# A change to a kernel

A Trainium2 kernel in raw Bass. Each change is traced through the code before it is run; then its result is given, and at the end why.

## The inputs

The reference program's inputs, by name, type and shape:

~~~text
x: float32 [64, 128, 512]
ctx_2048: float32 [64, 128, 512]
L0_attn_Wq: float32 [512, 512]
L0_attn_bq: float32 [512]
L0_attn_Wk: float32 [512, 512]
L0_attn_bk: float32 [512]
L0_attn_Wv: float32 [512, 512]
L0_attn_bv: float32 [512]
L0_attn_Wo: float32 [512, 512]
L0_attn_bo: float32 [512]
L0_xattn_Wi: float32 [1536, 16]
L0_xattn_bi: float32 [16]
L0_xattn_Wf: float32 [1536, 16]
L0_xattn_bf: float32 [16]
L0_xattn_ln_scale: float32 [512]
L0_ffn_select_weight: float32 [8, 512, 8]
L0_ffn_select_mean_diff: float32 [8, 512]
L0_ffn_imp_center: float32 [8]
L0_ffn_imp_slope: float32 [8]
L0_ffn_lora_update: float32 [8, 512, 8]
L0_ffn_lora_degen: float32 [8, 512, 8]
L0_ffn_bias_w: float32 [8, 512]
L0_ffn_debias_w: float32 [8, 512]
~~~

## The kernel

This version passes the check below. Parts that the changes do not touch are left out, as marked.

~~~python
from collections import namedtuple
from contextlib import ExitStack
import concourse.bass as bass
from concourse import mybir
ALU = mybir.AluOpType
# ... lines 6 to 11 stand in the diff
E = 512
CH = E // P
H = 16
D = E // H
HD = D + 1
G = 16
GW = 32 + H
NX = 8
NR = 8
NW = 2 * NX * NR + NX
NL = NX * NR + NX
LN_EPS = 1e-5
# ... lines 24 to 30 stand in the diff
        self.k, self.regs, self.dma, self.u = k, regs, dma, u
    def older(self, n):
        return Tile(self.k - n, self.regs, self.dma, self.u)
    def parity(self):
        return self.k % 2
    def real(self):
        return self.regs is not None or 0 <= self.k < NT
    def index(self):
        return self.k if self.u is None else self.u * 2 + self.k
def upto(tile, back=0):
    if tile.regs is None:
        return min(max(tile.k + 1 - back, 0), NT)
    return tile.regs[tile.k + 1 - back]
def upto_quarter(tile, j):
    if tile.regs is None:
        return 4 * tile.k + j + 1
    return tile.regs[("quarter", 4 * tile.k + j + 1)]
def landed(tile, pieces):
    if tile.dma is None:
        return 16 * pieces * (tile.k // 2 + 1)
    return tile.dma[(pieces, tile.k // 2 + 1)]
def stored(tile):
    return 16 * tile.k if tile.dma is None else tile.dma[("out", tile.k)]
def bass_decoder(nc, x, ctx, wq, wk, wv, wo, bqkv, bo, rope, ident, mask_l, mask_r, head_rows,
                 w_gate, b_gate, ln_scale, w_expert, debias, degen, expert_rows, out):
    with ExitStack() as stack:
        def sb(name, shape, dt=F32):
# ... lines 58 to 67 stand in the diff
        bo_sb = sb("bo_sb", [P, E])
        rope_sb = sb("rope_sb", [P, 4, D])
        id_sb = sb("id_sb", [P, P])
        mask_l_sb = sb("mask_l_sb", [P, P], BF16)
# ... lines 72 to 76 left out
        lns_sb = sb("lns_sb", [P, E])
# ... lines 78 to 81 left out
        degen_sb = sb("degen_sb", [NL, E])
        xrow_sb = sb("xrow_sb", [P, 3, NX])
        eps_ln = sb("eps_ln", [P, 1])
        half_neg = sb("half_neg", [P, H])
        zeros = sb("zeros", [H, P])
# ... lines 87 to 95 stand in the diff
        VG = [sb(f"VG{i}", [P, CH, P]) for i in range(2)]
        neg_max = sb("neg_max", [P, G])
        ex = sb("ex", [P, G, P])
# ... lines 99 to 105 stand in the diff
        ve1 = sb("ve1", [P, 1])
        rs1 = sb("rs1", [P, 1])
        x1 = [sb(f"x1_{i}", [P, E]) for i in range(2)]
        cb = [sb(f"cb{i}", [P, E]) for i in range(2)]
        c1 = [sb(f"c1_{i}", [P, H, HD]) for i in range(2)]
# ... lines 111 to 120 left out
        FM = sb("FM", [H, P])
        m_rest = sb("m_rest", [H, P])
        m_mid = sb("m_mid", [H, P], BF16)
        Mp = sb("Mp", [80, P], BF16)
# ... lines 125 to 131 stand in the diff
        h_rec = sb("h_rec", [P, H])
        hn = sb("hn", [P, H, D])
        h_sum = sb("h_sum", [P, H])
        cen = sb("cen", [P, H, D])
        cen2 = sb("cen2", [P, H, D])
# ... lines 137 to 143 stand in the diff
        mv2 = sb("mv2", [P, 2])
        ve2 = sb("ve2", [P, 1])
        rs2 = sb("rs2", [P, 1])
        x2 = [sb(f"x2_{i}", [P, E]) for i in range(2)]
# ... lines 148 to 168 left out
        y3 = sb("y3", [P, E])
        st3 = sb("st3", [P, 6])
        mv3 = sb("mv3", [P, 2])
        ve3 = sb("ve3", [P, 1])
# ... lines 173 to 182 stand in the diff
            st2_sb mv2_sb ve2_sb rs2_sb x2_sb rs2sq_sb
            x2T_ps x2T_sb F_ps fz_sb fz2_sb fn1_sb fn2_sb fn3_sb fs_sb fu_sb fv_sb fe_sb fe1_sb
            gate_sb gmax_sb gkey_sb gkmax_sb oh_sb L_sb LT_ps LT_sb Y_ps y3_sb st3_sb mv3_sb
            ve3_sb rs3_sb yo_sb""".split()
        four = "S_ps ex_sb exn_sb PT_ps PT_sb D_ps Dx_sb Dm_sb QK_ps C_sb".split()
        two = "H_ps x_in c_in r_in".split()
        semaphores = {n: sem(n) for n in once + each + ["y_out"]}
# ... lines 190 to 198 stand in the diff
            (debias_sb[:], debias.rearrange("(c p) n -> p c n", p=P)), (degen_sb[:], degen),
            (xrow_sb[:], expert_rows.unsqueeze(0).broadcast_to([P, 3, NX])),
        ]
        CONST_IN = 16 * len(consts)
        def steps(eng, step, quarters=()):
            for t in range(PEEL):
                step(Tile(t))
            with eng.Fori(PEEL // 2, NT // 2) as u:
                regs = {k: eng.snap(u * 2 + k) for k in range(-LAGS - 1, 3)}
                regs |= {("quarter", k): eng.snap(u * 8 + k) for k in quarters}
                dma = {(n, k): eng.snap(u * (16 * n) + 16 * n * k) for n in (1, 4) for k in range(-1, 2)}
                dma |= {("out", k): eng.snap(u * 32 + 16 * k) for k in range(-LAGS, -LAGS + 2)}
                for k in range(2):
                    step(Tile(k, regs, dma, u))
# ... lines 213 to 217 left out
        def _(sp):
            for dst, src in consts:
                sp.dma_start(dst, src).then_inc(s.const_in, 16)
            def load_x(t):
                for q in range(4):
                    sp.dma_start(xb[t.parity()][32 * q:32 * q + 32, :], x_v[t.index(), q]).then_inc(
                        s.x_in[t.parity()], 16)
            def load_res(t):
                sp.dma_start(xr[t.parity()][:], x[t.index()]).then_inc(s.r_in[t.parity()], 16)
            def load_ctx(t):
                sp.dma_start(cb[t.parity()][:], ctx[t.index()]).then_inc(s.c_in[t.parity()], 16)
            def store(t):
                sp.wait_ge(s.yo_sb, upto(t))
# ... lines 231 to 236 stand in the diff
                    sp.wait_ge(s.xT_ps, upto(nxt, 2))
                    load_x(nxt)
                    sp.wait_ge(s.xres_sb, upto(nxt, 2))
                    load_res(nxt)
                if c.real():
                    sp.wait_ge(s.cT_ps, upto(c, 2))
                    sp.wait_ge(s.c1_sb, upto(c, 2))
# ... lines 244 to 248 left out
            with sp.Fori(PEEL // 2, NT // 2 - 1) as u:
                regs = {k: sp.snap(u * 2 + k) for k in range(-LAGS - 1, 3)}
                for k in range(2):
                    step(Tile(k, regs, None, u))
            for t in range(NT - 2, NT + LAGS):
                step(Tile(t))
            sp.wait_ge(s.y_out, 16 * NT)
        @block.tensor
        def _(pe):
            mm = nc.tensor.matmul
            def transposes(dst, src):
                for c in range(CH):
                    last = nc.tensor.transpose(dst[:, c * P:(c + 1) * P], src[:, c * P:(c + 1) * P], id_sb[:])
                return last
            def p_xT(a):
                pe.wait_ge(s.x_in[a.parity()], landed(a, 4))
                pe.wait_ge(s.C_sb[0], upto(a, 3))
# ... lines 266 to 301 stand in the diff
            def p_v(a):
                pe.wait_ge(s.q_rot, upto(a))
                p_proj(a, 2, 6, s.v_ps)
            def p_VG(a):
                pe.wait_ge(s.VT_sb, upto(a))
                pe.wait_ge(s.k_rot, upto(a))
                for c in range(CH):
                    last = nc.tensor.transpose(bank[4][:, c * P:(c + 1) * P],
                                               VT[:, c, :], id_sb[:])
                last.then_inc(s.VG_ps, 1)
            def a_S(b, parts):
                pe.wait_ge(s.QT_sb, upto(b))
                pe.wait_ge(s.KT_sb, upto(b))
                q_v, k_v = QT[b.parity()], KT[b.parity()]
                for j in parts:
                    pe.wait_ge(s.Dx_sb[j], upto(b, 2))
                    mm(bank[j][:], mask_l_sb[:], mask_r_sb[:], start=True, stop=True, skip_group_check=True)
                    rows = slice(32 * j, 32 * j + 32)
                    for c in range(CH):
                        last = mm(bank[j][:, c * P:(c + 1) * P], q_v[rows, c, :], k_v[rows, c, :],
                                  start=False, stop=True, skip_group_check=True)
                    last.then_inc(s.S_ps[j], 1)
            def a_PT(b):
                for j in range(4):
                    pe.wait_ge(s.exn_sb[j], upto(b))
                    for c in range(CH):
                        last = nc.tensor.transpose(bank[j][:, c * P:(c + 1) * P], ex[:, 4 * j + c, :], id_sb[:])
                    last.then_inc(s.PT_ps[j], 1)
            def a_O(b):
                pe.wait_ge(s.VG_sb, upto(b))
                pe.wait_ge(s.VT_sb, upto(b, -1))
                for j in range(4):
                    pe.wait_ge(s.PT_sb[j], upto(b))
                    for c in range(CH):
                        last = mm(bank[6][32 * j:32 * j + 32, c * P:(c + 1) * P],
                                  VG[b.parity()][:, c, 32 * j:32 * j + 32], PT[:, 4 * j + c, :],
                                  start=True, stop=True, tile_position=(0, 32 * j))
# ... lines 339 to 356 stand in the diff
                transposes(bank[6], cb[c.parity()]).then_inc(s.cT_ps, 1)
            def m_x1T(c):
                pe.wait_ge(s.x1_sb, upto(c))
                pe.wait_ge(s.r1_sb, upto(c))
                transposes(bank[5], x1[c.parity()]).then_inc(s.x1T_ps, 1)
            def m_gate(c):
                pe.wait_ge(s.x1T_sb, upto(c))
                pe.wait_ge(s.cT_sb, upto(c))
                for n in range(CH):
                    mm(bank[5][0:GW, 0:P], wg_sb[:, 0, n, :], x1T[:, n, :], start=(n == 0), stop=False)
                for n in range(CH):
                    last = mm(bank[5][0:GW, 0:P], wg_ctx[:, n, :], cT[:, n, :], start=False, stop=(n == CH - 1))
                last.then_inc(s.gate_ps, 1)
            def m_aT(c):
                pe.wait_ge(s.pads_set, PADS)
                pe.wait_ge(s.FM_sb, upto(c))
                nc.tensor.transpose(bank[5][:, 0:H], a_row[:], id_sb[0:H, 0:H])
                nc.tensor.transpose(bank[5][:, H:2 * H], FM[:], id_sb[0:H, 0:H]).then_inc(s.aT_ps, 1)
            def m_D(c):
                pe.wait_ge(s.Mp_sb, upto(c))
                pe.wait_ge(s.Mmid2_sb, upto(c))
                for j in range(4):
                    pe.wait_ge(s.PT_sb[j], upto(c, -1))
                    for n in range(CH):
                        last = mm(bank[j][:, n * P:(n + 1) * P], head_sb[:, 4 * n + j, :], Mp[:],
                                  start=True, stop=True)
                    last.then_inc(s.D_ps[j], 1)
            def m_QK(c, j):
                free = ((s.VG_sb, upto(c, -2)), (s.fn1_sb, upto(c, 2)), (s.y3_sb, upto(c, 2)), (s.C_sb[1], upto(c)))
                pe.wait_ge(*free[j])
                if j == 1 and c.regs is None:
                    pe.wait_ge(s.hn_sb, upto(c, 1))
                rows = slice(32 * j, 32 * j + 32)
                b = QK_BANKS[j]
                for n in range(CH):
                    last = mm(bank[b][:, n * P:(n + 1) * P], cT[rows, n, :], x1T[rows, n, :], start=True, stop=True)
                last.then_inc(s.QK_ps[j], 1)
            def x_x2T(f):
                pe.wait_ge(s.x2_sb, upto(f))
                pe.wait_ge(s.hn_sb, upto(f, -1))
                transposes(bank[7], x2[f.parity()]).then_inc(s.x2T_ps, 1)
            def x_F(f):
                pe.wait_ge(s.x2T_sb, upto(f))
                for c in range(CH):
                    last = mm(bank[7][:, 0:NW], x2T[:, c, :], wx_sb[:, c, :], start=(c == 0), stop=(c == CH - 1))
                last.then_inc(s.F_ps, 1)
            def x_LT(f):
                pe.wait_ge(s.L_sb, upto(f))
                pe.wait_ge(s.oh_sb, upto(f))
                pe.wait_ge(s.acol_sb, upto(f, -2))
                pe.wait_ge(s.eFM_sb, upto(f, -2))
# ... lines 408 to 433 stand in the diff
                    settle(a)
                if a.real():
                    p_xT(a)
# ... lines 437 to 473 left out
        def _(act):
            def copy4(dst, b):
                return nc.scalar.activation(dst, bank[b][:], ACT.Copy)
# ... lines 477 to 483 stand in the diff
                copy4(VG[a.parity()][:].rearrange("p c n -> p (c n)"), 4).then_inc(s.VG_sb, 1)
            def a_exp(b, j):
                act.wait_ge(s.max_sb, upto_quarter(b, j))
                act.wait_ge(s.PT_ps[j], upto(b, 1))
                for c in range(CH):
                    g = 4 * j + c
                    last = nc.scalar.activation(ex[:, g, :], bank[j][:, c * P:(c + 1) * P], ACT.Exp,
                                                bias=neg_max[:, g:g + 1], accum_out=w_sum[:, g:g + 1])
                last.then_inc(s.ex_sb[j], 1)
            def a_PT(b, j):
                act.wait_ge(s.PT_ps[j], upto(b))
                act.wait_ge(s.O_ps, upto(b, 1))
                copy4(PT[:, 4 * j:4 * j + 4, :].rearrange("p g m -> p (g m)"), j).then_inc(s.PT_sb[j], 1)
# ... lines 497 to 503 stand in the diff
                copy4(x1T[:].rearrange("p c n -> p (c n)"), 5).then_inc(s.x1T_sb, 1)
            def m_cT(c):
                act.wait_ge(s.cT_ps, upto(c))
                act.wait_ge(s.QK_ps[3], upto(c, 1))
                copy4(cT[:].rearrange("p c n -> p (c n)"), 6).then_inc(s.cT_sb, 1)
# ... lines 509 to 513 left out
            def m_eFM(c):
                act.wait_ge(s.acol_sb, upto(c))
                act.wait_ge(s.hn1_sb, upto(c, 1))
                nc.scalar.activation(eFM[:], bank[5][:, H:2 * H], ACT.Exp, scale=-1.0).then_inc(s.eFM_sb, 1)
# ... lines 518 to 524 stand in the diff
                                                bias=a_col[:, h:h + 1])
                last.then_inc(s.Dx_sb[j], 1)
            def r_sq(e):
                act.wait_ge(s.cen_sb, upto(e))
                act.wait_ge(s.hvar_sb, upto(e, 1))
                nc.scalar.activation(cen2[:], cen[:], ACT.Square).then_inc(s.cen2_sb, 1)
            def x_x2T(f):
                act.wait_ge(s.x2T_ps, upto(f))
                act.wait_ge(s.F_ps, upto(f, 1))
                copy4(x2T[:].rearrange("p c n -> p (c n)"), 7).then_inc(s.x2T_sb, 1)
            def x_exp(f):
                act.wait_ge(s.fv_sb, upto(f))
                act.wait_ge(s.fe1_sb, upto(f, 1))
# ... lines 538 to 543 stand in the diff
                    p_xT(a)
                if b.real():
                    a_exp(b, 0)
                if c.real():
# ... lines 548 to 577 left out
        def _(pool):
            tt = nc.gpsimd.tensor_tensor
            def p_xres(a):
                pool.wait_ge(s.r_in[a.parity()], landed(a, 1))
                pool.wait_ge(s.r1_sb, upto(a, 2))
                tt(xres[a.parity()][:], xr[a.parity()][:], bo_sb[:], ALU.add).then_inc(s.xres_sb, 1)
# ... lines 584 to 590 stand in the diff
                tt(c1[c.parity()][:, :, 0:D], cb[c.parity()][:].rearrange("p (h d) -> p h d", d=D),
                   ones_f[:, 0:1].unsqueeze(2).broadcast_to([P, H, D]), ALU.mult).then_inc(s.c1_sb, 1)
            def a_scale(b, j):
                pool.wait_ge(s.rec_sb, upto_quarter(b, j))
                tt(ex[:, 4 * j:4 * j + 4, :], ex[:, 4 * j:4 * j + 4, :],
                   w_rec[:, 4 * j:4 * j + 4].unsqueeze(2).broadcast_to([P, 4, P]), ALU.mult).then_inc(s.exn_sb[j], 1)
            def m_mask(c, j):
                pool.wait_ge(s.pads_set, PADS)
                pool.wait_ge(s.Dx_sb[j], upto(c))
                nc.gpsimd.affine_select(Dx[:, j], Dx[:, j], compare_op=ALU.is_ge, fill=0.0, base=0,
                                        pattern=[[0, CH], [1, P]],
                                        channel_multiplier=-1).then_inc(s.Dm_sb[j], 1)
            def r_head(e):
                pool.wait_ge(s.hve_sb, upto(e))
                pool.wait_ge(s.y1_sb, upto(e, 1))
# ... lines 606 to 616 stand in the diff
                tt(r2[:], y2[:], x1[e.parity()][:], ALU.add).then_inc(s.r2_sb, 1)
            def rsqrt(t, ve, rs, ve_sem, rs_sem, used):
                pool.wait_ge(ve_sem, upto(t))
                pool.wait_ge(used, upto(t, 1))
                tt(rs[:], ve[:], half_neg[:, 0:1], ALU.pow).then_inc(rs_sem, 1)
            pool.wait_ge(s.const_in, CONST_IN)
            nc.gpsimd.memset(half_neg[:], -0.5).then_inc(s.pads_set, 1)
            for i in range(2):
                last = nc.gpsimd.memset(c1[i][:], 1.0)
# ... lines 626 to 632 stand in the diff
                    p_xres(a)
                if c.real():
                    m_c1(c)
                if b.real():
# ... lines 637 to 654 left out
                if b.real():
                    rsqrt(b, ve1, rs1, s.ve1_sb, s.rs1_sb, s.x1_sb)
            steps(pool, step, range(-3, 5))
        @block.vector
        def _(dve):
            tt = nc.vector.tensor_tensor
            ts = nc.vector.tensor_scalar
            stt = nc.vector.scalar_tensor_tensor
            red = nc.vector.tensor_reduce
            def rotate(t, n, b, ps, done, summed, part):
                src = bank[b][:].rearrange("p (h d) -> p h d", d=D)
                cos = rope_sb[:, 2 * n, :].unsqueeze(1).broadcast_to([P, H, D])
                sin = rope_sb[:, 2 * n + 1, :].unsqueeze(1).broadcast_to([P, H, D])
                other = rot[n][1][:].rearrange("p (h d) -> p h d", d=D)
                if part == 0:
                    dve.wait_ge(ps, upto(t))
                    dve.wait_ge(summed, upto(t, 1))
                    tt(rot[n][0][:].rearrange("p (h d) -> p h d", d=D), src, cos, ALU.mult)
                if part == 1:
                    tt(other[:, :, 0:D // 2], src[:, :, D // 2:D], sin[:, :, 0:D // 2], ALU.mult)
                if part == 2:
                    tt(other[:, :, D // 2:D], src[:, :, 0:D // 2], sin[:, :, D // 2:D], ALU.mult).then_inc(done, 1)
            def p_q(a):
                for part in range(3):
                    rotate(a, 0, 6, s.q_ps, s.q_rot, s.q_sum, part)
            def p_k(a, part):
                rotate(a, 1, 4, s.k_ps, s.k_rot, s.k_sum, part)
            def by_group(t):
                return t[:].rearrange("p c (h i) -> p h i c", i=8)
# ... lines 684 to 694 stand in the diff
                red(neg_max[:, 4 * j:4 * j + 4], bank[j][:].rearrange("p (g n) -> p g n", n=P), AX_X, ALU.max,
                    negate=True).then_inc(s.max_sb, 1)
            def a_rec(b, j):
                dve.wait_ge(s.ex_sb[j], upto(b))
                nc.vector.reciprocal(w_rec[:, 4 * j:4 * j + 4], w_sum[:, 4 * j:4 * j + 4]).then_inc(s.rec_sb, 1)
            def norm_stats(t, r, st, mv, ve, st_sem, mv_sem, ve_sem):
                nc.vector.bn_stats(st[:], r[:]).then_inc(st_sem, 1)
                dve.wait_ge(s.pads_set, PADS)
# ... lines 703 to 705 left out
                ts(ve[:], mv[:, 1:2], LN_EPS, None, ALU.add).then_inc(ve_sem, 1)
            def a_r1(b):
                dve.wait_ge(s.proj_ps, upto(b))
                dve.wait_ge(s.xres_sb, upto(b))
                tt(r1[:], bank[5][:], xres[b.parity()][:], ALU.add).then_inc(s.r1_sb, 1)
                dve.wait_ge(s.r1_sb, upto(b))
                norm_stats(b, r1, st1, mv1, ve1, s.st1_sb, s.mv1_sb, s.ve1_sb)
            def a_x1(b):
                dve.wait_ge(s.rs1_sb, upto(b))
                dve.wait_ge(s.r2_sb, upto(b, 2))
                ts(x1[b.parity()][:], r1[:], mv1[:, 0:1], rs1[:], ALU.subtract, ALU.mult).then_inc(s.x1_sb, 1)
            def m_gs(c):
                dve.wait_ge(s.gate_ps, upto(c))
                ts(gs[:], bank[5][0:GW, 0:P], bg_sb[:], None, ALU.add).then_inc(s.gs_sb, 1)
                dve.wait_ge(s.gs_sb, upto(c))
                stt(out=g_abs[32:GW, :], in0=gs[32:GW, :], scalar=-1.0, in1=gs[32:GW, :], op0=ALU.mult,
                    op1=ALU.min).then_inc(s.gabs_sb, 1)
            def m_logf(c):
                dve.wait_ge(s.gln_sb, upto(c))
                stt(out=log_f[:], in0=gs[32:GW, :], scalar=0.0, in1=g_ln[32:GW, :], op0=ALU.min,
                    op1=ALU.subtract).then_inc(s.logf_sb, 1)
            def m_scan(c, e):
                dve.wait_ge(s.logf_sb, upto(c))
                dve.wait_ge(s.aT_ps, upto(c, 1))
                dve.wait_ge(s.pads_set, PADS)
                nc.vector.tensor_tensor_scan(Fs[:], log_f[:], zeros[:], 0.0, ALU.add,
                                             ALU.add).then_inc(s.Fs_sb, 1)
# ... lines 733 to 735 left out
                tt(a_row[:], gs[0:H, :], Fs[:], ALU.subtract).then_inc(s.a_sb, 1)
# ... lines 737 to 740 left out
                tt(FM[:], Fs[:], M_row[:], ALU.add).then_inc(s.FM_sb, 1)
            def m_parts(c, a):
                dve.wait_ge(s.D_ps[3], upto(c, 1))
                ts(Mp[0:H, :], M_row[:], -1.0, None, ALU.mult).then_inc(s.Mhi_sb, 1)
# ... lines 745 to 747 left out
                stt(out=m_rest[:], in0=M_row[:], scalar=-1.0, in1=Mp[0:H, :], op0=ALU.mult,
                    op1=ALU.subtract).then_inc(s.Mrest_sb, 1)
# ... lines 750 to 753 left out
                nc.vector.tensor_copy(Mp[32:32 + H, :], m_rest[:]).then_inc(s.Mmid2_sb, 1)
# ... lines 755 to 757 left out
                tt(Mp[64:64 + H, :], m_rest[:], m_mid[:], ALU.subtract).then_inc(s.Mp_sb, 1)
            def m_acol(c):
                dve.wait_ge(s.aT_ps, upto(c))
                dve.wait_ge(s.Dx_sb[3], upto(c, 1))
                nc.vector.tensor_copy(a_col[:], bank[5][:, 0:H]).then_inc(s.acol_sb, 1)
# ... lines 763 to 770 stand in the diff
                for m in range(2):
                    dve.wait_ge(s.H_ps[m], upto(e))
                    hs = bank[(7, 4)[m]][:, 0:8 * HD].rearrange("p (h d) -> p h d", d=HD)
                    last = stt(out=h_n0[:, 8 * m:8 * m + 8], in0=hs[:, :, D], scalar=-1.0,
                               in1=eFM[:, 8 * m:8 * m + 8], op0=ALU.mult, op1=ALU.max)
                last.then_inc(s.hn0_sb, 1)
                dve.wait_ge(s.hn0_sb, upto(e))
                for m in range(2):
                    hs = bank[(7, 4)[m]][:, 0:8 * HD].rearrange("p (h d) -> p h d", d=HD)
                    last = tt(h_n1[:, 8 * m:8 * m + 8], hs[:, :, D], h_n0[:, 8 * m:8 * m + 8], ALU.max)
                last.then_inc(s.hn1_sb, 1)
                dve.wait_ge(s.hn1_sb, upto(e))
                ts(h_n2[:], h_n1[:], ML_EPS, None, ALU.add).then_inc(s.hn2_sb, 1)
# ... lines 784 to 786 left out
                for m in range(2):
                    hs = bank[(7, 4)[m]][:, 0:8 * HD].rearrange("p (h d) -> p h d", d=HD)
                    last = tt(hn[:, 8 * m:8 * m + 8, :], hs[:, :, 0:D],
                              h_rec[:, 8 * m:8 * m + 8].unsqueeze(2).broadcast_to([P, 8, D]), ALU.mult)
                last.then_inc(s.hn_sb, 1)
# ... lines 792 to 798 stand in the diff
                dve.wait_ge(s.cen2_sb, upto(e))
                red(h_var[:], cen2[:], AX_X, ALU.add).then_inc(s.hvar_sb, 1)
                dve.wait_ge(s.hvar_sb, upto(e))
                dve.wait_ge(s.hrs_sb, upto(e, 1))
                ts(h_ve[:], h_var[:], 1.0 / D, ML_EPS, ALU.mult, ALU.add).then_inc(s.hve_sb, 1)
            def r_r2(e):
                dve.wait_ge(s.r2_sb, upto(e))
                norm_stats(e, r2, st2, mv2, ve2, s.st2_sb, s.mv2_sb, s.ve2_sb)
            def r_x2(e):
                dve.wait_ge(s.rs2_sb, upto(e))
                tt(rs2sq[:], rs2[:], rs2[:], ALU.mult).then_inc(s.rs2sq_sb, 1)
                dve.wait_ge(s.rs2sq_sb, upto(e))
                ts(x2sq[e.parity()][:], mv2[:, 1:2], rs2sq[:], float(E), ALU.mult, ALU.mult)
                dve.wait_ge(s.x2T_ps, upto(e, 2))
                ts(x2[e.parity()][:], r2[:], mv2[:, 0:1], rs2[:], ALU.subtract, ALU.mult).then_inc(s.x2_sb, 1)
            def x_choose(f):
                dve.wait_ge(s.F_ps, upto(f))
                nw = NX * NR
                tt(fz[:], bank[7][:, 0:2 * nw], wx_shift[:, 0:2 * nw], ALU.subtract).then_inc(s.fz_sb, 1)
                stt(out=f_n1[:], in0=bank[7][:, 2 * nw:NW], scalar=-2.0, in1=wx_shift[:, 2 * nw:NW],
                    op0=ALU.mult, op1=ALU.add).then_inc(s.fn1_sb, 1)
                dve.wait_ge(s.fz_sb, upto(f))
                tt(fz2[:], fz[:, 0:nw].rearrange("p (n r) -> p n r", r=NR),
                   fz[:, 0:nw].rearrange("p (n r) -> p n r", r=NR), ALU.mult).then_inc(s.fz2_sb, 1)
                dve.wait_ge(s.fn1_sb, upto(f))
                dve.wait_ge(s.x2_sb, upto(f))
                ts(f_n2[:], f_n1[:], x2sq[f.parity()][:], None, ALU.add).then_inc(s.fn2_sb, 1)
                dve.wait_ge(s.fz2_sb, upto(f))
                red(f_sc[:], fz2[:], AX_X, ALU.add)
# ... lines 828 to 830 left out
                tt(f_s[:], f_sc[:], f_n3[:], ALU.mult).then_inc(s.fs_sb, 1)
                dve.wait_ge(s.fs_sb, upto(f))
                tt(f_u[:], f_s[:], xrow_sb[:, 0, :], ALU.subtract).then_inc(s.fu_sb, 1)
                dve.wait_ge(s.fu_sb, upto(f))
                tt(f_v[:], f_u[:], xrow_sb[:, 1, :], ALU.mult).then_inc(s.fv_sb, 1)
            def x_gate(f):
                dve.wait_ge(s.fe_sb, upto(f))
                ts(f_e1[:], f_e[:], 1.0, None, ALU.add).then_inc(s.fe1_sb, 1)
# ... lines 839 to 843 left out
                stt(out=g_key[:], in0=gate[:], scalar=g_max[:], in1=xrow_sb[:, 2, :], op0=ALU.is_equal,
                    op1=ALU.mult).then_inc(s.gkey_sb, 1)
                ts(g_rest[:], g_max[:], -1.0, 2.0, ALU.mult, ALU.add)
# ... lines 847 to 850 left out
                ts(L[:, NX * NR:NL], g_key[:], g_kmax[:], g_max[:], ALU.is_equal, ALU.mult).then_inc(s.oh_sb, 1)
                dve.wait_ge(s.oh_sb, upto(f))
                tt(L[:, 0:NX * NR].rearrange("p (n r) -> p n r", r=NR),
                   fz[:, NX * NR:2 * NX * NR].rearrange("p (n r) -> p n r", r=NR),
                   L[:, NX * NR:NL].unsqueeze(2).broadcast_to([P, NX, NR]), ALU.mult).then_inc(s.L_sb, 1)
# ... lines 856 to 859 left out
            def x_y3(f):
                dve.wait_ge(s.Y_ps, upto(f))
                dve.wait_ge(s.x2_sb, upto(f))
                stt(out=y3[:], in0=x2[f.parity()][:], scalar=g_rest[:], in1=bank[6][:], op0=ALU.mult,
                    op1=ALU.add).then_inc(s.y3_sb, 1)
                dve.wait_ge(s.y3_sb, upto(f))
                norm_stats(f, y3, st3, mv3, ve3, s.st3_sb, s.mv3_sb, s.ve3_sb)
            def x_yo(f):
                dve.wait_ge(s.rs3_sb, upto(f))
# ... lines 869 to 888 stand in the diff
                tt(wx_prod[:, c, 0:nw].rearrange("p (n r) -> p n r", r=NR),
                   wx_sb[:, c, 0:nw].rearrange("p (n r) -> p n r", r=NR),
                   center.unsqueeze(2).broadcast_to([P, NX, NR]), ALU.mult)
                last = tt(wx_prod[:, c, nw:2 * nw].rearrange("p (n r) -> p n r", r=NR),
                          wx_sb[:, c, nw:2 * nw].rearrange("p (n r) -> p n r", r=NR),
                          debias_sb[:, c, :].unsqueeze(2).broadcast_to([P, NX, NR]), ALU.mult)
            last.then_inc(s.prod_set, 1)
            tt(wx_prod[:, :, 2 * nw:NW], wx_sb[:, :, 2 * nw:NW], wx_sb[:, :, 2 * nw:NW],
               ALU.mult).then_inc(s.prod_set, 2)
            dve.wait_ge(s.shift_ps, 1)
            nc.vector.tensor_copy(wx_shift[:], bank[0][:, 0:NW]).then_inc(s.shift_set, 1)
            dve.wait_ge(s.shift_set, 1)
            def step(a):
                b, c, e, f = a.older(1), a.older(2), a.older(3), a.older(4)
# ... lines 903 to 908 stand in the diff
                    r_h(e)
                if c.real():
                    m_gs(c)
                if a.real():
# ... lines 913 to 932 left out
                    m_acol(c)
                if a.real():
                    p_T(a, 1)
                if e.real():
# ... lines 937 to 942 stand in the diff
                    x_y3(f)
                if c.real():
                    m_C(c, 1)
# ... lines 946 to 958 left out
def kernel(**inputs):
# ... lines 960 to 964 left out
    pair = np.arange(E).reshape(H, D // 2, 2).transpose(0, 2, 1).reshape(E)
    token = np.arange(P) % 32 * 4 + np.arange(P) // 32
    inv = (1.0 / 10000.0 ** (np.arange(0, D, 2, dtype=np.float32) / np.float32(D))).astype(np.float32)
# ... lines 968 to 970 left out
    scale = D ** -0.5
    rope = np.stack([cos2 * scale, sin2 * scale, cos2, sin2], 1).astype(np.float32)
# ... lines 973 to 981 left out
    def flat(a):
        return a.transpose(1, 0, 2).reshape(E, NX * NR)
# ... lines 984 to 987 left out
    arrays = {
        "x": i["x"], "ctx": i["ctx_2048"],
        "wq": i["L0_attn_Wq"][pair].T, "wk": i["L0_attn_Wk"][pair].T,
        "wv": i["L0_attn_Wv"].T, "wo": i["L0_attn_Wo"].T,
        "bqkv": np.concatenate([i["L0_attn_bq"][pair], i["L0_attn_bk"][pair], i["L0_attn_bv"]])[None],
        "bo": i["L0_attn_bo"][None],
        "rope": rope, "ident": np.eye(P, dtype=np.float32),
# ... lines 995 to 1001 left out
        "degen": np.concatenate([i["L0_ffn_lora_degen"].transpose(0, 2, 1).reshape(NX * NR, E),
# ... lines 1003 to 1012 left out
    out = nc.dram_tensor("out_dram", (NT, P, E), F32, kind="ExternalOutput").ap()
    bass_decoder(nc, out=out, **args)
    return run(nc, [ins], core_ids=[0]).results[0]["out_dram"]
~~~

## The check

Each version is built for the chip and then run in the instruction-level simulator with its race detector on. The run must end, and the outputs must be finite and agree with the reference within bounds. A version can fail by a data race, a semaphore race, a deadlock, NaN or inf, wrong values, a read of memory that it has not written, or a refusal by the build. The simulator fills memory that was never written with NaN and refuses most reads of bytes that still belong to an earlier tile.

## Change 1, to the kernel above

~~~diff
--- before.py
+++ after.py
@@ -6,6 +6,7 @@
 ACT = mybir.ActivationFunctionType
 AX_X = mybir.AxisListType.X
 F32 = mybir.dt.float32
+F32R = mybir.dt.float32r
 BF16 = mybir.dt.bfloat16
 P = 128
 NT = 64
@@ -24,7 +25,7 @@
 ML_EPS = 1e-6
 LAGS = 4
 QK_BANKS = 4, 7, 6, 7
-PADS = 4
+PADS = 7
 PEEL = 6
 class Tile:
     def __init__(self, k, regs=None, dma=None, u=None):
@@ -58,10 +59,9 @@
             return stack.enter_context(nc.sbuf_tensor(name, shape, dt))
         def sem(name):
             return stack.enter_context(nc.semaphore(name))
-        w_sb = [sb(f"w{n}_sb", [P, CH, E]) for n in "qkvo"]
-        bias_in = sb("bias_in", [1, 3 * E])
+        w_high = [sb(f"w{n}_high", [P, CH, E], F32R) for n in "qkvo"]
+        w_low = [sb(f"w{n}_low", [P, CH, E], F32R) for n in "qkvo"]
         bias3 = sb("bias3", [P, 3 * E], BF16)
-        bias_rest = sb("bias_rest", [1, 3 * E])
         bias_mid = sb("bias_mid", [1, 3 * E], BF16)
         ones_bf = sb("ones_bf", [P, P], BF16)
         ones_f = sb("ones_f", [P, P])
@@ -87,9 +87,9 @@
         xb = [sb(f"xb{i}", [P, E]) for i in range(2)]
         xr = [sb(f"xr{i}", [P, E]) for i in range(2)]
         xres = [sb(f"xres{i}", [P, E]) for i in range(2)]
-        xT = sb("xT", [P, CH, P])
+        x_high = sb("x_high", [P, CH, P], F32R)
+        x_low = sb("x_low", [P, CH, P], F32R)
         rot = [[sb(f"rot{n}{i}", [P, E]) for i in range(2)] for n in "qk"]
-        rsum = [sb(f"rsum{n}", [P, E]) for n in "qk"]
         QT = [sb(f"QT{i}", [P, CH, P]) for i in range(2)]
         KT = [sb(f"KT{i}", [P, CH, P]) for i in range(2)]
         VT = sb("VT", [P, CH, P])
@@ -99,7 +99,8 @@
         PT = sb("PT", [P, G, P])
         w_sum = sb("w_sum", [P, G])
         w_rec = sb("w_rec", [P, G])
-        OT = sb("OT", [P, CH, P])
+        O_high = sb("O_high", [P, CH, P], F32R)
+        O_low = sb("O_low", [P, CH, P], F32R)
         r1 = sb("r1", [P, E])
         st1 = sb("st1", [P, 6])
         mv1 = sb("mv1", [P, 2])
@@ -125,7 +126,6 @@
         a_col = sb("a_col", [P, H])
         eFM = sb("eFM", [P, H])
         Dx = sb("Dx", [P, 4, CH, P])
-        Cs = sb("Cs", [P, 4, CH, P])
         h_n0 = sb("h_n0", [P, H])
         h_n1 = sb("h_n1", [P, H])
         h_n2 = sb("h_n2", [P, H])
@@ -137,7 +137,6 @@
         h_var = sb("h_var", [P, H])
         h_ve = sb("h_ve", [P, H])
         h_rs = sb("h_rs", [P, H])
-        y1 = sb("y1", [P, H, D])
         y2 = sb("y2", [P, E])
         r2 = sb("r2", [P, E])
         st2 = sb("st2", [P, 6])
@@ -173,10 +172,10 @@
         rs3 = sb("rs3", [P, 1])
         yo = sb("yo", [P, E])
         bank = [stack.enter_context(nc.psum_tensor(f"bank{i}", [P, 512], F32)) for i in range(8)]
-        once = """const_in ones_set bias_step bias_parts bias_set prod_set shift_ps
-            shift_set pads_set""".split()
-        each = """xT_ps xT_sb q_ps k_ps v_ps q_rot k_rot q_sum k_sum QT_sb KT_sb VT_sb VG_ps VG_sb xres_sb
-            max_sb rec_sb O_ps OT_sb proj_ps r1_sb st1_sb mv1_sb ve1_sb rs1_sb x1_sb
+        once = """const_in w_in bias_step prod_set shift_ps
+            shift_set pads_set high_set low_set""".split()
+        each = """xT_ps xhigh_sb xlow_sb q_ps k_ps v_ps q_rot k_rot q_sum k_sum QT_sb KT_sb VT_sb VG_ps VG_sb xres_sb
+            max_sb rec_sb O_ps Ohigh_sb Olow_sb proj_ps r1_sb st1_sb mv1_sb ve1_sb rs1_sb x1_sb
             x1T_ps x1T_sb cT_ps cT_sb c1_sb gate_ps gs_sb gabs_sb gexp_sb gln_sb logf_sb
             Fs_sb a_sb M_sb FM_sb Mhi_sb Mrest_sb Mmid2_sb Mp_sb aT_ps acol_sb eFM_sb
             hn0_sb hn1_sb hn2_sb hrec_sb hn_sb hsum_sb cen_sb cen2_sb hvar_sb hve_sb hrs_sb y1_sb y2_sb r2_sb
@@ -190,9 +189,14 @@
         semaphores |= {n: [sem(f"{n}{j}") for j in range(4)] for n in four}
         semaphores |= {n: [sem(f"{n}{j}") for j in range(2)] for n in two}
         s = namedtuple("Semaphores", semaphores)(**semaphores)
+        w_in = [[ex[:, 4 * c:4 * c + 4, :].rearrange("p g n -> p (g n)") for c in range(CH)],
+                [PT[:, 4 * c:4 * c + 4, :].rearrange("p g n -> p (g n)") for c in range(CH)],
+                [Dx[:, c].rearrange("p c n -> p (c n)") for c in range(CH)],
+                [y3[:], yo[:], r1[:], r2[:]]]
+        bias_in = [t[0:1, :] for t in (rot[0][0], rot[0][1], rot[1][0])]
+        bias_rest = [t[0:1, :] for t in (x1[0], x1[1], x2[0])]
         consts = [
-            *[(w_sb[n][:], w.rearrange("(c p) n -> p c n", p=P)) for n, w in enumerate((wq, wk, wv, wo))],
-            (bias_in[:], bqkv), (bo_sb[:], bo.broadcast_to([P, E])), (rope_sb[:], rope), (id_sb[:], ident),
+            *[(bias_in[n], bqkv[:, n * E:(n + 1) * E]) for n in range(3)], (bo_sb[:], bo.broadcast_to([P, E])), (rope_sb[:], rope), (id_sb[:], ident),
             (mask_l_sb[:], mask_l), (mask_r_sb[:], mask_r), (head_sb[:], head_rows),
             (wg_sb[:], w_gate.rearrange("(m c p) n -> p m c n", p=P, c=CH)), (bg_sb[:], b_gate),
             (lns_sb[:], ln_scale.broadcast_to([P, E])), (wx_sb[:], w_expert.rearrange("(c p) n -> p c n", p=P)),
@@ -231,6 +235,9 @@
                 sp.dma_start(out[t.index()], yo[:]).then_inc(s.y_out, 16)
             load_x(Tile(0))
             load_res(Tile(0))
+            for n, w in enumerate((wq, wk, wv, wo)):
+                for c in range(CH):
+                    sp.dma_start(w_in[n][c], w[c * P:(c + 1) * P]).then_inc(s.w_in, 16)
             def step(a):
                 nxt, c, f = a.older(-1), a.older(1), a.older(4)
                 if nxt.real() and not (nxt.regs is None and nxt.k >= NT):
@@ -266,36 +273,44 @@
                 transposes(bank[4], xb[a.parity()]).then_inc(s.xT_ps, 1)
             def p_bias(n, b):
                 mm(bank[b][:], ones_bf[:], bias3[:, n * E:(n + 1) * E], start=True, stop=False)
-            def p_chunk(n, b, c):
-                return mm(bank[b][:], xT[:, c, :], w_sb[n][:, c, :], start=False, stop=(c == CH - 1))
+            def high_pass(b, x_t, n, c, first=False):
+                stationary = x_t[:, c, :]
+                mm(bank[b][:], stationary, w_high[n][:, c, :], start=first, stop=False)
+                mm(bank[b][:], stationary, w_low[n][:, c, :], start=False, stop=False)
+            def low_passes(b, x_low_t, n):
+                for c in range(CH):
+                    last = mm(bank[b][:], x_low_t[:, c, :], w_high[n][:, c, :], start=False,
+                              stop=(c == CH - 1))
+                return last
             def p_proj(a, n, b, out_sem):
                 p_bias(n, b)
                 for c in range(CH):
-                    last = p_chunk(n, b, c)
-                last.then_inc(out_sem, 1)
+                    high_pass(b, x_high, n, c)
+                low_passes(b, x_low, n).then_inc(out_sem, 1)
             def p_q_r_H(a, e):
                 if a.real():
-                    pe.wait_ge(s.xT_sb, upto(a))
+                    pe.wait_ge(s.xhigh_sb, upto(a))
                     pe.wait_ge(s.cT_sb, upto(a, 2))
                     p_bias(0, 6)
                 if e.real():
                     for j in range(4):
                         pe.wait_ge(s.C_sb[j], upto(e))
                     pe.wait_ge(s.c1_sb, upto(e))
-                for c, heads in enumerate((range(0, 6), range(6, 12), range(12, H), ())):
+                for c in range(CH):
                     if a.real():
-                        last_q = p_chunk(0, 6, c)
+                        high_pass(6, x_high, 0, c)
                     if e.real():
-                        for h in heads:
+                        for h in range(4 * c, 4 * c + 4):
                             m = h // 8
                             if h == 8:
-                                pe.wait_ge(s.xT_sb, upto(e, -3))
-                            last_h = mm(bank[(7, 4)[m]][:, (h % 8) * HD:(h % 8 + 1) * HD], Cs[:, h % 4, h // 4, :],
+                                pe.wait_ge(s.xlow_sb, upto(e, -3))
+                            last_h = mm(bank[(7, 4)[m]][:, (h % 8) * HD:(h % 8 + 1) * HD], Dx[:, h % 4, h // 4, :],
                                         c1[e.parity()][:, h, :], start=True, stop=True)
                             if h % 8 == 7:
                                 last_h.then_inc(s.H_ps[m], 1)
                 if a.real():
-                    last_q.then_inc(s.q_ps, 1)
+                    pe.wait_ge(s.xlow_sb, upto(a))
+                    low_passes(6, x_low, 0).then_inc(s.q_ps, 1)
             def p_k(a):
                 pe.wait_ge(s.hn_sb, upto(a, 3))
                 p_proj(a, 1, 4, s.k_ps)
@@ -339,18 +354,19 @@
                 last.then_inc(s.O_ps, 1)
             def a_proj_m_QK(b, c):
                 if b.real():
-                    pe.wait_ge(s.OT_sb, upto(b))
+                    pe.wait_ge(s.Ohigh_sb, upto(b))
                     pe.wait_ge(s.LT_sb, upto(b, 3))
                     if b.regs is None:
                         pe.wait_ge(s.acol_sb, upto(b, 1))
                         pe.wait_ge(s.eFM_sb, upto(b, 1))
                 for n in range(CH):
                     if b.real():
-                        last = mm(bank[5][:], OT[:, n, :], w_sb[3][:, n, :], start=(n == 0), stop=(n == CH - 1))
+                        high_pass(5, O_high, 3, n, first=(n == 0))
                     if c.real() and n < 3:
                         m_QK(c, n + 1)
                 if b.real():
-                    last.then_inc(s.proj_ps, 1)
+                    pe.wait_ge(s.Olow_sb, upto(b))
+                    low_passes(5, O_low, 3).then_inc(s.proj_ps, 1)
             def m_cT(c):
                 pe.wait_ge(s.c_in[c.parity()], landed(c, 1))
                 pe.wait_ge(s.C_sb[2], upto(c, 1))
@@ -408,26 +424,25 @@
                 nc.tensor.transpose(bank[5][0:NL, 0:P], L[:], id_sb[:]).then_inc(s.LT_ps, 1)
             def x_Y(f):
                 pe.wait_ge(s.LT_sb, upto(f))
-                pe.wait_ge(s.OT_sb, upto(f, -3))
+                pe.wait_ge(s.Olow_sb, upto(f, -3))
                 mm(bank[6][:], LT[:], degen_sb[:], start=True, stop=True).then_inc(s.Y_ps, 1)
             def settle(a):
                 pe.wait_ge(s.VG_sb, upto(a, 1))
                 for j in range(4):
                     pe.wait_ge(s.Dx_sb[j], upto(a, 3))
                     pe.wait_ge(s.C_sb[j], upto(a, 3))
-                pe.wait_ge(s.OT_sb, upto(a, 2))
+                pe.wait_ge(s.Olow_sb, upto(a, 2))
                 pe.wait_ge(s.fn1_sb, upto(a, 5))
                 pe.wait_ge(s.y3_sb, upto(a, 5))
             pe.wait_ge(s.const_in, CONST_IN)
             pe.wait_ge(s.prod_set, 3)
-            pe.wait_ge(s.ones_set, 2)
+            pe.wait_ge(s.pads_set, PADS)
             for c in range(CH):
                 last = mm(bank[0][:, 0:NW], ones_f[:], wx_prod[:, c, :], start=(c == 0), stop=(c == CH - 1))
             last.then_inc(s.shift_ps, 1)
             pe.wait_ge(s.shift_set, 1)
-            pe.wait_ge(s.bias_set, 1)
-            pe.wait_ge(s.bias_parts, 2)
-            pe.wait_ge(s.pads_set, PADS)
+            pe.wait_ge(s.bias_step, 15)
+            pe.wait_ge(s.low_set, 4)
             def step(a):
                 b, c, e, f = a.older(1), a.older(2), a.older(3), a.older(4)
                 if a.regs is None:
@@ -477,7 +492,7 @@
             def p_xT(a):
                 act.wait_ge(s.xT_ps, upto(a))
                 act.wait_ge(s.v_ps, upto(a, 1))
-                copy4(xT[:].rearrange("p c n -> p (c n)"), 4).then_inc(s.xT_sb, 1)
+                copy4(x_high[:].rearrange("p c n -> p (c n)"), 4).then_inc(s.xhigh_sb, 1)
             def p_VG(a):
                 act.wait_ge(s.VG_ps, upto(a))
                 act.wait_ge(s.O_ps, upto(a, 2))
@@ -497,7 +512,7 @@
             def a_OT(b):
                 act.wait_ge(s.O_ps, upto(b))
                 act.wait_ge(s.proj_ps, upto(b, 1))
-                copy4(OT[:].rearrange("p c n -> p (c n)"), 6).then_inc(s.OT_sb, 1)
+                copy4(O_high[:].rearrange("p c n -> p (c n)"), 6).then_inc(s.Ohigh_sb, 1)
             def m_x1T(c):
                 act.wait_ge(s.x1T_ps, upto(c))
                 act.wait_ge(s.QK_ps[3], upto(c, 1))
@@ -518,7 +533,7 @@
             def m_Dx(c, j):
                 act.wait_ge(s.D_ps[j], upto(c))
                 act.wait_ge(s.acol_sb, upto(c))
-                act.wait_ge(s.C_sb[j], upto(c, 1))
+                act.wait_ge(s.H_ps[1], upto(c, 1))
                 for n in range(CH):
                     h = 4 * n + j
                     last = nc.scalar.activation(Dx[:, j, n, :], bank[j][:, n * P:(n + 1) * P], ACT.Exp,
@@ -538,6 +553,11 @@
                 nc.scalar.activation(f_e[:], f_v[:], ACT.Exp, scale=-1.0).then_inc(s.fe_sb, 1)
             nc.scalar.preload_act_table_set("natural_log_exp_and_others")
             act.wait_ge(s.const_in, CONST_IN)
+            act.wait_ge(s.w_in, 16 * 4 * CH)
+            for n in range(4):
+                for c in range(CH):
+                    last = nc.scalar.activation(w_high[n][:, c, :], w_in[n][c], ACT.Copy)
+                last.then_inc(s.high_set, 1)
             def step(a):
                 b, c, e, f = a.older(1), a.older(2), a.older(3), a.older(4)
                 if a.real():
@@ -584,7 +604,7 @@
             def p_rot(a, n):
                 pool.wait_ge((s.q_rot, s.k_rot)[n], upto(a))
                 pool.wait_ge((s.QT_sb, s.KT_sb)[n], upto(a, 1))
-                tt(rsum[n][:], rot[n][0][:], rot[n][1][:], ALU.add).then_inc((s.q_sum, s.k_sum)[n], 1)
+                tt(rot[n][0][:], rot[n][0][:], rot[n][1][:], ALU.add).then_inc((s.q_sum, s.k_sum)[n], 1)
             def m_c1(c):
                 pool.wait_ge(s.c_in[c.parity()], landed(c, 1))
                 pool.wait_ge(s.H_ps[1], upto(c, 2))
@@ -606,11 +626,10 @@
                 tt(h_rs[:], h_ve[:], half_neg[:], ALU.pow).then_inc(s.hrs_sb, 1)
                 pool.wait_ge(s.hrs_sb, upto(e))
                 pool.wait_ge(s.cen_sb, upto(e))
-                pool.wait_ge(s.y2_sb, upto(e, 1))
-                tt(y1[:], cen[:], h_rs[:].unsqueeze(2).broadcast_to([P, H, D]), ALU.mult).then_inc(s.y1_sb, 1)
+                tt(cen[:], cen[:], h_rs[:].unsqueeze(2).broadcast_to([P, H, D]), ALU.mult).then_inc(s.y1_sb, 1)
                 pool.wait_ge(s.y1_sb, upto(e))
                 pool.wait_ge(s.r2_sb, upto(e, 1))
-                tt(y2[:], y1[:].rearrange("p h d -> p (h d)"), lns_sb[:], ALU.mult).then_inc(s.y2_sb, 1)
+                tt(y2[:], cen[:].rearrange("p h d -> p (h d)"), lns_sb[:], ALU.mult).then_inc(s.y2_sb, 1)
                 pool.wait_ge(s.y2_sb, upto(e))
                 pool.wait_ge(s.x1_sb, upto(e))
                 pool.wait_ge(s.x2_sb, upto(e, 1))
@@ -626,7 +645,11 @@
             last.then_inc(s.pads_set, 1)
             tt(wg_ctx[:], wg_sb[:, 1], wg_sb[:, 2], ALU.add).then_inc(s.pads_set, 1)
             pool.wait_ge(s.pads_set, PADS)
-            pool.wait_ge(s.ones_set, 2)
+            for n in (2, 3):
+                pool.wait_ge(s.high_set, n + 1)
+                for c in range(CH):
+                    last = tt(w_low[n][:, c, :], w_in[n][c], w_high[n][:, c, :], ALU.subtract)
+                last.then_inc(s.low_set, 1)
             def step(a):
                 b, c, e, f = a.older(1), a.older(2), a.older(3), a.older(4)
                 if a.real():
@@ -684,11 +707,20 @@
             def p_T(a, n):
                 dve.wait_ge((s.q_sum, s.k_sum)[n], upto(a))
                 dve.wait_ge(s.S_ps[3], upto(a, 2))
-                nc.vector.transpose(by_group((QT, KT)[n][a.parity()]), rsum[n][:]).then_inc((s.QT_sb, s.KT_sb)[n], 1)
+                nc.vector.transpose(by_group((QT, KT)[n][a.parity()]), rot[n][0][:]).then_inc((s.QT_sb, s.KT_sb)[n], 1)
             def p_VT(a):
                 dve.wait_ge(s.v_ps, upto(a))
                 dve.wait_ge(s.VG_ps, upto(a, 1))
                 nc.vector.transpose(by_group(VT), bank[6][:]).then_inc(s.VT_sb, 1)
+            def low_part(t, b, high, low, high_sem, low_sem, used):
+                dve.wait_ge(high_sem, upto(t))
+                dve.wait_ge(used, upto(t, 1))
+                tt(low[:].rearrange("p c n -> p (c n)"), bank[b][:], high[:].rearrange("p c n -> p (c n)"),
+                   ALU.subtract).then_inc(low_sem, 1)
+            def p_low(a):
+                low_part(a, 4, x_high, x_low, s.xhigh_sb, s.xlow_sb, s.v_ps)
+            def a_low(b):
+                low_part(b, 6, O_high, O_low, s.Ohigh_sb, s.Olow_sb, s.proj_ps)
             def a_max(b, j):
                 dve.wait_ge(s.S_ps[j], upto(b))
                 dve.wait_ge(s.ex_sb[j], upto(b, 1))
@@ -763,8 +795,7 @@
             def m_C(c, j):
                 dve.wait_ge(s.QK_ps[j], upto(c))
                 dve.wait_ge(s.Dm_sb[j], upto(c))
-                dve.wait_ge(s.H_ps[1], upto(c, 1))
-                stt(out=Cs[:, j], in0=bank[QK_BANKS[j]][:].rearrange("p (c n) -> p c n", n=P),
+                stt(out=Dx[:, j], in0=bank[QK_BANKS[j]][:].rearrange("p (c n) -> p c n", n=P),
                     scalar=float(D) ** -0.5, in1=Dx[:, j], op0=ALU.mult, op1=ALU.mult).then_inc(s.C_sb[j], 1)
             def r_h(e):
                 dve.wait_ge(s.eFM_sb, upto(e))
@@ -792,7 +823,7 @@
                 dve.wait_ge(s.hn_sb, upto(e))
                 red(h_sum[:], hn[:], AX_X, ALU.add).then_inc(s.hsum_sb, 1)
                 dve.wait_ge(s.hsum_sb, upto(e))
-                dve.wait_ge(s.y1_sb, upto(e, 1))
+                dve.wait_ge(s.y2_sb, upto(e, 1))
                 stt(out=cen[:], in0=h_sum[:].unsqueeze(2).broadcast_to([P, H, D]), scalar=-1.0 / D, in1=hn[:],
                     op0=ALU.mult, op1=ALU.add).then_inc(s.cen_sb, 1)
             def r_var(e):
@@ -869,20 +900,27 @@
                 dve.wait_ge(s.y_out, stored(f))
                 ts(yo[:], y3[:], mv3[:, 0:1], rs3[:], ALU.subtract, ALU.mult).then_inc(s.yo_sb, 1)
             nc.vector.memset(bias3[:], 0.0)
-            nc.vector.memset(Mp[:], 0.0).then_inc(s.bias_set, 1)
+            nc.vector.memset(Mp[:], 0.0).then_inc(s.pads_set, 1)
             nc.vector.memset(zeros[:], 0.0).then_inc(s.pads_set, 1)
-            nc.vector.memset(ones_f[:], 1.0).then_inc(s.ones_set, 1)
-            nc.vector.memset(ones_bf[:], 1.0).then_inc(s.ones_set, 1)
+            nc.vector.memset(ones_f[:], 1.0).then_inc(s.pads_set, 1)
+            nc.vector.memset(ones_bf[:], 1.0).then_inc(s.pads_set, 1)
             dve.wait_ge(s.const_in, CONST_IN)
-            dve.wait_ge(s.bias_set, 1)
-            nc.vector.tensor_copy(bias3[0:1, :], bias_in[:]).then_inc(s.bias_step, 1)
-            dve.wait_ge(s.bias_step, 1)
-            tt(bias_rest[:], bias_in[:], bias3[0:1, :], ALU.subtract).then_inc(s.bias_step, 1)
-            dve.wait_ge(s.bias_step, 2)
-            nc.vector.tensor_copy(bias_mid[:], bias_rest[:]).then_inc(s.bias_step, 1)
-            nc.vector.tensor_copy(bias3[32:33, :], bias_rest[:]).then_inc(s.bias_parts, 1)
-            dve.wait_ge(s.bias_step, 3)
-            tt(bias3[64:65, :], bias_rest[:], bias_mid[:], ALU.subtract).then_inc(s.bias_parts, 1)
+            dve.wait_ge(s.pads_set, PADS)
+            for n in range(3):
+                cols = slice(n * E, (n + 1) * E)
+                nc.vector.tensor_copy(bias3[0:1, cols], bias_in[n]).then_inc(s.bias_step, 1)
+                dve.wait_ge(s.bias_step, 5 * n + 1)
+                tt(bias_rest[n], bias_in[n], bias3[0:1, cols], ALU.subtract).then_inc(s.bias_step, 1)
+                dve.wait_ge(s.bias_step, 5 * n + 2)
+                nc.vector.tensor_copy(bias_mid[:, cols], bias_rest[n]).then_inc(s.bias_step, 1)
+                nc.vector.tensor_copy(bias3[32:33, cols], bias_rest[n]).then_inc(s.bias_step, 1)
+                dve.wait_ge(s.bias_step, 5 * n + 3)
+                tt(bias3[64:65, cols], bias_rest[n], bias_mid[:, cols], ALU.subtract).then_inc(s.bias_step, 1)
+            for n in range(2):
+                dve.wait_ge(s.high_set, n + 1)
+                for c in range(CH):
+                    last = tt(w_low[n][:, c, :], w_in[n][c], w_high[n][:, c, :], ALU.subtract)
+                last.then_inc(s.low_set, 1)
             nw = NX * NR
             for c in range(CH):
                 center = wx_sb[:, c, 2 * nw:NW]
@@ -903,6 +941,9 @@
                 if b.real():
                     for j in range(4):
                         a_max(b, j)
+                if a.real():
+                    p_low(a)
+                if b.real():
                     for j in range(4):
                         a_rec(b, j)
                 if e.real():
@@ -937,6 +978,8 @@
                     r_r2(e)
                 if f.real():
                     x_LT(f)
+                if b.real():
+                    a_low(b)
                 if c.real():
                     m_C(c, 0)
                 if f.real():
~~~

### Trace

1. The diff in order, without judgement.
   - `PADS` goes from 4 to 7; `F32R` appears.
   - `w_sb` becomes `w_high`/`w_low`; `xT` becomes `x_high`/`x_low`; `OT` becomes `O_high`/`O_low`.
   - `bias_in`, `bias_rest`, `rsum`, `Cs` and `y1` are dropped. Semaphores `w_in`, `high_set`, `low_set`, `xlow_sb`, `Olow_sb` are added.
   - Weights are staged in `ex`, `PT`, `Dx`, `y3`, `yo`, `r1`, `r2`; biases in rows of `rot`, `x1`, `x2`.
   - PE: three products per projection (banks 4, 5, 6), heads split 4 per chunk, new low waits.
   - ACT: set-up copies; `m_Dx` waits on `H_ps[1]`.
   - Pool: sums `rot[n][0]` and scales `cen` in place; makes two `w_low`.
   - DVE: `p_low`, `a_low`, in-place `m_C`, bias loop, two `w_low`.

2. Counts of set-up semaphores.
   - `pads_set`: Pool gives half_neg, c1 and wg_ctx, 3. DVE gives Mp, zeros, ones_f and ones_bf, 4. The sum is 7 = `PADS`.
   - `w_in`: 4 weights × 4 chunks × 16 = 256, and `act.wait_ge(s.w_in, 16 * 4 * CH)` asks 256, the full total, so no partial count of shared DMAs is used.
   - `bias_step`: five per n, waits 5n+1, 5n+2, 5n+3, total 15, all from DVE.
   - `high_set`: 4 from ACT alone; DVE waits 1 and 2, Pool 3 and 4.
   - `low_set`: 2 from DVE and 2 from Pool; the only wait is 4.
   `CONST_IN` follows `len(consts)`. All agree.

3. Can set-up deadlock? ACT needs only DMAs. Pool needs `pads_set` 7, which includes DVE memsets issued before DVE's first wait; DVE's own wait for 7 needs Pool's three, which stand before Pool's wait. PE needs `prod_set` 3, which follows DVE's bias and weight work, and DVE then needs `shift_ps` from PE, issued before PE waits for `bias_step` or `low_set`. No cycle.

4. Does any loop write reach a staging buffer while weights are still there? PE waits `low_set` 4 and `bias_step` 15 before its first `p_xT`. `ex` needs `max_sb`, hence `S_ps`; `PT` needs `PT_ps`; `Dx` needs `D_ps`; `r1` needs `proj_ps`; `r2`, `y3` and `yo` lie further down. `rot` needs `q_ps`, `x1` and `x2` later still. Pool's early `m_c1` and `p_xres` touch none of them. `low_set` also implies that ACT has finished reading, since each low part waits for `high_set`. Closed by `pe.wait_ge(s.low_set, 4)`.

5. Shapes and operands. `ex[:, 4c:4c+4, :]` flattens to [128, 512], like each `Dx[:, c]`; `w[c*P:(c+1)*P]` is [128, 512]; `bqkv` slices are [1, 512]. Pool's new operands are SBUF only. DVE's `low_part` takes one PSUM input and one SBUF input, within the single PSUM input the Trainium skill's PSUM page allows. `w_high[n][:, c, :]` has 512 columns, so each product fills one bank. All `F32R` tiles are written under that dtype by ACT, DVE or Pool before PE reads them.

6. Accumulation groups. q, k, v start with `p_bias` `start=True`, then 8 high and 4 low products, stop on the last. The projection starts at n=0 in bank 5. Interleaved QK writes go to banks 7, 6, 7 and H to 7 and 4, so no foreign start clears bank 5 or 6. Missing is only low × low, of second order.

7. Bank 4, read twice now. `p_low` waits `xhigh_sb`, so ACT has left the bank. Who overwrites it next? H's second half: at h == 8, `upto(e, -3)` with e = a−3 gives a+1, so tile a's `xlow_sb`. For tiles 0 to 2 without e, the wait before `low_passes` stands ahead of `p_k`. In the tail the count clamps to 64, already reached. `x_low` reuse waits `v_ps`; `x_high` reuse does too, and v follows q on PE, which waited for `xlow_sb`.

8. Could the wait on `xlow_sb` hang? DVE runs `p_low(a)` after four `a_max(b, j)`, needing `S_ps` of b. PE's placement of `a_S` is in lines left out; the printed lines show no S held behind `p_q_r_H`. `a_max` also needs `ex_sb` of b−1, from the previous step, and `p_low` precedes `r_h(e)`, the DVE consumer of H. Nothing printed closes a ring.

9. Bank 6. `a_low` waits `Ohigh_sb`; `x_Y` waits `Olow_sb` with `upto(f, -3)`, which is tile b. Is there a ring? QK 2 inside `a_proj_m_QK` waits `y3_sb`, which comes after `a_low` on DVE; `a_low` itself needs only `Ohigh_sb` and the older `proj_ps`. DVE work ahead of it, `x_LT(f)`, needs `LT_ps`, and `x_Y` already waited for `LT_sb`. So `x_Y` gains a wait only on the next DVE item. `O_high` is rewritten after `proj_ps`, whose low passes waited for `Olow_sb`. Holds at b = 0 as well: count 1 against 1.

10. `Dx` in place of `Cs`. For tile c: ACT writes, Pool masks, DVE multiplies onto the same elements, PE reads after `C_sb[j]`. The rewrite now waits `H_ps[1]` of c−1; that increment sits on h = 15, after every head. H(c−1) is issued by PE in this step from `C_sb` of the previous step, so ACT does not wait on its own later work. At c = 0 the wait is 0. The removed wait in `m_C` is carried through `Dm_sb`, `Dx_sb` and `H_ps[1]`.

11. `rot[n][0]` in place. Pool reads and writes after `q_rot`; DVE transposes after `q_sum`. Next tile's `rotate` overwrites the buffer: is the transpose done? It stands earlier on the same in-order DVE queue, which the Trainium skill calls strict FIFO, and the DVE pipe drains between operations; what orders this write after the read is `S_ps`: PE's `a_S` waits for `QT_sb` and `KT_sb`, and DVE's `a_max` waits for `S_ps` in the next step, before `rotate`. It is ordered.

12. `cen` in place. ACT's Square reads `cen`; Pool writes it only after `hrs_sb`, which follows hve, hvar and `cen2_sb`. `y2` reads it after `y1_sb`; DVE's next `cen` waits `y2_sb` of e−1, moved from `y1_sb`. The old `y2_sb` wait for `y1` is no longer needed.

13. Space: removed are 32 + 6 + 6 + 2 + 4 + 2 + 8 + 2 = 62 KiB per partition, added 64 + 4 + 4 = 72, so growth is 10 KiB. A rough sum of the printed tiles is near 180 KiB against about 208; declarations in left-out lines prevent an exact total.

14. Weighing: no certain fault is found. The riskiest new access is DVE's second read of bank 4 while H wants that bank, closed by `pe.wait_ge(s.xlow_sb, upto(e, -3))`. Residual doubt lies in space and the unseen PE order. The forecast is a pass.

Verdict before the run: it passes the check (chance of passing: 77 in 100).

### Result

The version failed with a data race.

~~~text
PsumBankConflict: PSUM bank conflict (core 0): PE WRITE(bank6) and the earlier DVE READ(bank6) both use PSUM bank 6, partitions 0-31, and nothing orders them: the earlier instruction is DVE instruction #104 and engine PE is only synchronized with DVE instructions through #102.
Prior Instruction I-3963 : DVE TensorTensor wait:S[proj_ps]>=1 out=[dt.float32r@O_low_set:[[512, 128], [1, 512]]] in=[dt.float32@bank6_set:[[512, 128], [1, 512]], dt.float32r@O_high_set:[[512, 128], [1, 512]]] op=AluOpType.subtract  update:S[Olow_sb]++1
Current Instruction I-713 :  PE Matmult wait:S[y3_sb]>=0 out=[dt.float32@bank6_set:[[512, 128], [1, 128]]] in=[dt.float32@x1T_set+32768:[[512, 32], [1, 128]], dt.float32@cT_set+32768:[[512, 32], [1, 128]]] start_tensor_calc=True stop_tensor_calc=True tile_size=(32, 128) tile_position=(64, 0) 
~~~

## Trying a fix

PE's write is `m_QK(0, 2)`: partition 64 of `cT` and `x1T` gives j = 2, and `QK_BANKS[2]` is bank 6. DVE's read is the new `a_low` for b = 1 (`proj_ps` >= 1). ACT's copy used to be the last reader of O, and `Ohigh_sb` proves only that copy. QK 2 waits for `y3_sb` at `upto(c, 2)`. From c = 2 on that is tile f, whose `x_y3` follows `a_low(b)` on DVE; for c = 0 and 1 the count is 0 and f is not real, so neither this wait nor `x_Y` orders the read. QK 2 itself must wait for `Olow_sb` of tile c + 1 in the unrolled steps. Waiting before the whole projection would also delay the high products. The printed bank 4 overwrites are covered by `xlow_sb`.

~~~diff
--- before.py
+++ after.py
@@ -401,4 +401,6 @@
                 free = ((s.VG_sb, upto(c, -2)), (s.fn1_sb, upto(c, 2)), (s.y3_sb, upto(c, 2)), (s.C_sb[1], upto(c)))
                 pe.wait_ge(*free[j])
+                if j == 2 and c.regs is None:
+                    pe.wait_ge(s.Olow_sb, upto(c, -1))
                 if j == 1 and c.regs is None:
                     pe.wait_ge(s.hn_sb, upto(c, 1))
~~~

For c = 0 the wait asks `Olow_sb` for 2, exactly tile b = 1; for c = 1 it asks 3. In the last steps `upto` clamps to 64. No new ring shows: QK 3 in the same function already waits for `C_sb[1]`, which DVE signals after `a_low(b)`, and `a_low` needs no QK. The loop keeps its order through `y3_sb`. Left-out lines and a later fault hidden by this stop remain the risk. Chance of passing: 83 in 100.

The patched version passed the check.

The run confirms the order by the detector; the patched version was not run on a chip. The patch cures the fault and keeps the whole change. At c = 0 and 1, QK 2 and the high products of chunk 2 behind it now follow `a_low(b)`; QK 3 and what comes after it already did, through `C_sb[1]`. From c = 2 on, in unrolled steps, the wait repeats an order that `y3_sb` already gives.

## Why change 1 failed

PE may rewrite a quadrant of a bank only once every other engine's earlier reads of it have ended. Before the change `pe.wait_ge(s.OT_sb, upto(b))` ahead of the loop gave that for O in bank 6. A chip can be harmed: the Trainium skill's PSUM page says a TensorE write meeting a VectorE read on one bank and quadrant raises `PSUM_COLLISION`, and the product may overwrite O before the subtraction reads it.

The trace in hindsight. Step 9 went wrong. It noted that "QK 2 inside `a_proj_m_QK` waits `y3_sb`, which comes after `a_low` on DVE", but used this only to look for a ring. It never asked whether that wait protects bank 6 on the first trips. Its one early check, b = 0, has no real c and so no QK.

The line `if j == 1 and c.regs is None:` already showed a wait that only the unrolled tiles take, and so a reason to evaluate QK's other lagged counts there.

Step 6 listed bank 6 among QK's banks but tested it only against other accumulation groups; its "no foreign start clears bank 5 or 6" holds only while a projection's group is open there, since QK 2 itself starts in bank 6. Step 14 then ranked bank 4 as the riskiest read. Step 11 overstates its rule: a next operation that is not held starts before the pipe empties. The patched version was built, so space, the doubt of step 13, was no obstacle.

To carry over. When a change adds a second engine's read of a PSUM bank, find every later writer of that bank and evaluate its wait for the first tiles too, where a lagged count clamps to zero and orders nothing.
